# A change to a kernel

A Trainium2 kernel in raw Bass. Each change is traced through the code before it is run; then its result is given, and at the end why.

## The inputs

From the reference program:

~~~python
kernel_name = 'mk_conv_preact_d4_conv_nchw16_r2_c6fa05'
~~~

The reference program's inputs, by name, type and shape:

~~~text
x: float32 [8, 16, 112, 112]
L0_conv_w_qkv: float32 [48, 16]
L0_conv_w_proj: float32 [16, 16]
L0_conv_b_proj: float32 [16]
L0_conv_rel_pos_h: float32 [7, 1]
L0_conv_rel_pos_w: float32 [7, 1]
L1_conv_weight: float32 [16, 144]
L2_conv_W: float32 [4, 4, 48, 48, 3, 3]
L2_conv_b: float32 [4, 4, 48]
L3_conv_weight_int8: float32 [16, 16, 3, 3]
L3_conv_scale_weight: float32 [16]
L3_conv_bias: float32 [16]
~~~

## The kernel

This version passes the check below. Parts that the changes do not touch are left out, as marked.

~~~python
import numpy as np
import concourse.bass as bass
from concourse import mybir
from contextlib import ExitStack
FP32 = mybir.dt.float32
BF16 = mybir.dt.bfloat16
ALU = mybir.AluOpType
ACT = mybir.ActivationFunctionType
AX = mybir.AxisListType
B, CH, H, W = 8, 16, 112, 112
PW = 4
WPX = PW * PW
BLK = 8
BROWS = H // 4
XW = W // 2
BP = BLK * CH
WROWS = BROWS // PW
CHUNK = PW * XW
NWIN = XW // PW
SUBS = 2
SW = NWIN // SUBS
NSUB = WROWS * SUBS
G = H // 2
HG = G // 2
XP = W + 2
EPS = 1e-5
COLS, ROWS = 4, 4
RIGHT, UP, DOWN = 0, 1, 2
NQ = 4
QG = G // NQ
QX = W // NQ
QN = QG * QX
def cell_outs(col, row):
    if col == COLS - 1:
        return [RIGHT] if row == ROWS - 1 else [DOWN]
    return {0: [DOWN, RIGHT], ROWS - 1: [UP, RIGHT]}.get(row, [DOWN, UP, RIGHT])
def has_pair(col, row):
    return col > 0
def has_single(col, row):
    return col == 0 or 0 < row < ROWS - 1
CELLS = [(c, r) for c in range(COLS) for r in range(ROWS)]
LAST = (COLS - 1, ROWS - 1)
HALF_OF = {(0, 0): 1, (0, 1): 0, (0, 2): 1, (1, 0): 2, (1, 1): 0, (2, 0): 1, (2, 1): 0, (3, 0): 1, (3, 1): 0}
INPUT = ("input", 2)
def out_place(col, row, out):
    if out == RIGHT:
        return ("pair", row, 0)
    if out == UP:
        return ("pair", row - 1, 1)
    return ("half", HALF_OF[col, row]) if (col, row) in HALF_OF else ("pair", 3, 1)
def in_places(col, row):
    if col == 0:
        return [INPUT if row == 0 else out_place(0, row - 1, DOWN)]
    got = [("pair", row, 0), ("pair", row, 1)]
    return got + ([out_place(col, row - 1, DOWN)] if has_single(col, row) else [])
def single_place(col, row):
    return in_places(col, row)[-1]
def strips_of(col, row, u):
    return (u, u + 2) if has_single(col, row) else (2 * u, 2 * u + 1)
BODY = [((2, 2), 1), ((3, 0), 1), ((2, 3), 1), ((3, 1), 1), ((0, 0), 0), ((3, 2), 1), ((0, 1), 0), ((3, 3), 1),
        ((0, 2), 0), ((1, 0), 0), ((0, 3), 0), ((1, 1), 0), ((1, 2), 0), ((2, 0), 0), ((1, 3), 0), ((2, 1), 0)]
EARLY_BODY = [x for x in BODY if not x[1]]
LATE_BODY = [x for x in BODY if x[1]]
def units_of(body):
    return [(cell, o, u) for cell, late in body for o in cell_outs(*cell) for u in range(2)]
UNITS_F, UNITS, UNITS_L = units_of(EARLY_BODY), units_of(BODY), units_of(LATE_BODY)
NF, NB, NL = len(UNITS_F), len(UNITS), len(UNITS_L)
NS = NF + (B - 1) * NB + NL
def body_of(m):
    return (EARLY_BODY if m < 0 else LATE_BODY if m == B - 1 else BODY) if isinstance(m, int) else BODY
def units_in(m):
    return units_of(body_of(m))
def unit_base(m):
    return 0 if isinstance(m, int) and m < 0 else m * NB + NF
def n_dmas(key):
    return 2 if key[0] == "pair" else 6
def count_halos():
    n = {}
    need = {}
    def wrote(m, what, key):
        n[key] = n.get(key, 0) + n_dmas(key)
        need[m, what] = [(key, n[key])]
    for m in range(-1, B):
        if m < B - 1:
            wrote(m, "conv1", INPUT)
            wrote(m, "input", INPUT)
        for (cell, late) in body_of(m):
            need[m, cell] = [(key, n[key]) for key in in_places(*cell)]
# ... lines 89 to 92 left out
    return need
HALOS = count_halos()
def halo_values(m, what):
    if isinstance(m, int):
        return [(key, 16 * v) for key, v in HALOS[m, what]]
    got = []
    for (key, v), (_, v1) in zip(HALOS[0, what], HALOS[1, what]):
        for j in range(B - 2):
            assert (key, v + j * (v1 - v)) in HALOS[j, what]
        got.append((key, m * (16 * (v1 - v)) + 16 * v))
    return got
PE_FIRST = {0: [("qkv", 0, 0), ("conv1", 0, 0), ("conv1", 1, 0), ("mean2", 0, 0), ("var2", 0, 0), ("qkv", 1, 0)],
            5: [("proj", 0, 0), ("qkv", 2, 0)], 12: [("proj", 1, 0), ("qkv", 3, 0)],
            19: [("proj", 2, 0), ("qkv", 4, 0)], 26: [("proj", 3, 0), ("qkv", 5, 0)],
            30: [("proj", 4, 0), ("qkv", 6, 0)], 35: [("proj", 5, 0)], 40: [("proj", 6, 0)],
            41: [("mean1", 0, 0)], 42: [("var1", 0, 0), ("mean0", 0, 1)], 43: [("var0", 0, 1)],
            45: [("qkv", 0, 1)], 46: [("conv1", 0, 1)], 47: [("conv1", 1, 1)], 48: [("mean2", 0, 1)],
            49: [("var2", 0, 1)]}
PE_MID = {0: [("qkv", 1, 0)], 4: [("proj", 0, 0), ("qkv", 2, 0)], 10: [("proj", 1, 0), ("qkv", 3, 0)],
          27: [("proj", 2, 0), ("qkv", 4, 0)], 43: [("proj", 3, 0), ("qkv", 5, 0)],
          48: [("proj", 4, 0), ("qkv", 6, 0)], 52: [("proj", 5, 0)], 57: [("proj", 6, 0)], 58: [("mean1", 0, 0)],
          59: [("var1", 0, 0), ("mean0", 0, 1)], 60: [("var0", 0, 1)], 62: [("qkv", 0, 1)],
          63: [("conv1", 0, 1)], 64: [("conv1", 1, 1)], 65: [("mean2", 0, 1)], 66: [("var2", 0, 1)]}
PE_BEFORE = {0: [("qkv", 1, 0)], 4: [("proj", 0, 0), ("qkv", 2, 0)], 10: [("proj", 1, 0), ("qkv", 3, 0)],
             27: [("proj", 2, 0), ("qkv", 4, 0)], 43: [("proj", 3, 0), ("qkv", 5, 0)],
             48: [("proj", 4, 0), ("qkv", 6, 0)], 52: [("proj", 5, 0)], 57: [("proj", 6, 0)],
             58: [("mean1", 0, 0)], 59: [("var1", 0, 0)], 63: [("conv1", 0, 1), ("conv1", 1, 1)],
             64: [("mean2", 0, 1)], 65: [("var2", 0, 1)]}
ACT_FIRST = {0: [("qkv", 0, 0), ("exp", 0, 0), ("qkv", 1, 0), ("exp", 1, 0)], 3: [("exp", 2, 0)],
             5: [("qkv", 2, 0)], 6: [("exp", 3, 0)], 9: [("exp", 4, 0)], 11: [("qkv", 3, 0)],
             12: [("exp", 5, 0)], 16: [("exp", 6, 0)], 19: [("qkv", 4, 0), ("exp", 7, 0)], 23: [("exp", 8, 0)],
             26: [("qkv", 5, 0), ("exp", 9, 0)], 28: [("exp", 10, 0)], 30: [("qkv", 6, 0), ("exp", 11, 0)],
             33: [("exp", 12, 0)], 35: [("exp", 13, 0)], 45: [("qkv", 0, 1)], 46: [("exp", 0, 1)]}
ACT_MID = {0: [("qkv", 1, 0), ("exp", 1, 0)], 2: [("exp", 2, 0)], 4: [("qkv", 2, 0), ("exp", 3, 0)],
           7: [("exp", 4, 0)], 10: [("qkv", 3, 0)], 11: [("exp", 5, 0)], 19: [("exp", 6, 0)],
           26: [("qkv", 4, 0)], 27: [("exp", 7, 0)], 38: [("exp", 8, 0)], 43: [("qkv", 5, 0), ("exp", 9, 0)],
           45: [("exp", 10, 0)], 48: [("qkv", 6, 0), ("exp", 11, 0)], 50: [("exp", 12, 0)], 53: [("exp", 13, 0)],
           62: [("qkv", 0, 1)], 63: [("exp", 0, 1)]}
ACT_BEFORE = {0: [("qkv", 1, 0), ("exp", 1, 0)], 2: [("exp", 2, 0)], 4: [("qkv", 2, 0), ("exp", 3, 0)],
              7: [("exp", 4, 0)], 10: [("qkv", 3, 0)], 11: [("exp", 5, 0)], 19: [("exp", 6, 0)],
              26: [("qkv", 4, 0)], 27: [("exp", 7, 0)], 38: [("exp", 8, 0)], 43: [("qkv", 5, 0), ("exp", 9, 0)],
              45: [("exp", 10, 0)], 48: [("qkv", 6, 0), ("exp", 11, 0)], 50: [("exp", 12, 0)],
              53: [("exp", 13, 0)]}
SP_FIRST = {0: ["input"], 6: ["xb"], 40: ["xa"], 44: ["conv1"]}
SP_MID = {0: ["input"], 4: ["xb"], 34: ["x3"], 52: ["xa"], 60: ["conv1"]}
SP_BEFORE = {0: ["input"], 4: ["xb"], 34: ["x3"], 60: ["conv1"]}
SP_LATE = {0: ["input"], 34: ["x3"]}
SP_LAST = {NL - 4: ["last"]}
SHARED_MID, SHARED_LATE, SHARED_LAST = [(0, 0), (0, 1), (0, 2), (0, 3)], [(0, 0), (0, 1), (0, 2), (0, 3)], []
def shared_in(m):
    return {-1: [], B - 2: SHARED_LATE, B - 1: SHARED_LAST}.get(m, SHARED_MID) if isinstance(m, int) else SHARED_MID
def n_shared(m, end):
    return sum(cell in shared_in(m) for cell, _, _ in units_in(m)[:end])
def vec_value(m, k):
    per = sum(cell in SHARED_MID for cell, _, _ in UNITS)
    if not isinstance(m, int):
        return m * per + n_shared(m, k + 1)
    return max(min(m, B - 2), 0) * per + (n_shared(B - 2, NB) if m == B - 1 else 0) + n_shared(m, k + 1)
def sides(m, first, mid, before, late={}, last={}):
    return {-1: first, B - 3: before, B - 2: late, B - 1: last}.get(m, mid) if isinstance(m, int) else mid
W_PAIR, W_SINGLE, _n = {}, {}, 0
for _c in CELLS:
    for _o in cell_outs(*_c):
        for _has, _at in ((has_pair, W_PAIR), (has_single, W_SINGLE)):
            if _has(*_c):
                _at[_c, _o] = _n
                _n += 3 * 32
W_ALL = _n
def conv_block(nc, x, wqkv, wproj, bproj, rel_bias, w1, wc, bc, w3, sw3, b3, g_all, ident, out):
    ctx = ExitStack()
    with ctx:
        def sb(name, shape, dt=FP32):
            return ctx.enter_context(nc.sbuf_tensor(name, shape, dt))
        def sem(name):
            return ctx.enter_context(nc.semaphore(name))
        x3_dram = nc.dram_tensor("x3_scratch", [B, 128, QG * W], FP32, kind="Internal").ap()
        prm_dram = nc.dram_tensor("prm_scratch", [2, B * 2 * CH], FP32, kind="Internal").ap()
        amax_dram = nc.dram_tensor("amax_scratch", [128], FP32, kind="Internal").ap()
        P = [sb(f"pair{r}", [128, G, XP]) for r in range(ROWS)]
        S = [sb(f"half{k}", [128, HG, XP]) for k in range(3)]
# ... lines 173 to 183 left out
        XA = sb("x_block", [BP, BROWS * XW])
        XB = sb("stream0", [128, QG, W])
        QKV = sb("qkv", [BP, 2, 3, CHUNK])
        E = sb("scores", [BP, 2, SW, WPX * WPX])
# ... lines 188 to 198 left out
        all3 = sb("meanvar3_all", [128, 4, B])
        nm0 = sb("norm0", [BP, 4])
        nm1 = sb("norm1", [128, 4])
        nm2 = sb("norm2", [128, 4])
# ... lines 203 to 209 left out
        conv_ps = ctx.enter_context(nc.psum_tensor("conv_banks", [128, 4, 512], FP32))
        side_ps = ctx.enter_context(nc.psum_tensor("side_banks", [128, 3, 512], FP32))
        stat_ps = ctx.enter_context(nc.psum_tensor("stat_bank", [128, 512], FP32))
        relw = E[:, 0, 0, :]
        def stat(k):
            return stat_ps[:, CHUNK + 16 * k:CHUNK + 16 * (k + 1)]
        proj_ps = stat_ps[:, 0:CHUNK]
        E_LEN = SW * WPX * WPX
# ... lines 218 to 221 left out
        def row_max(m):
            return m[:].unsqueeze(2).to_broadcast([BP, SW * WPX, WPX])
        def first_sum(kind, j):
            return conv_ps[0:BP, 2 * (kind == "num") + j % 2, 0:SW * WPX]
        flat = [t[:].rearrange("p g x -> p (g x)") for t in (*P, *S)]
        XF = [flat[t][:, 0:G * W] for t in range(2)]
        VF = flat[2]
        Q = [flat[3].bitcast(BF16)[:, t * G * XP:(t + 1) * G * XP].rearrange("p (g x) -> p g x", g=G)
             for t in range(2)]
        QH = [flat[4 + t].bitcast(BF16).rearrange("p (g x) -> p g x", g=G) for t in range(2)]
# ... lines 232 to 292 left out
        out_stored = sem("out_stored")
        def wait_halos(eng, m, what, kinds=("pair", "half", "input")):
            for key, value in halo_values(m, what):
                if key[0] in kinds:
                    eng.wait_ge(halo[key], value)
        def unit_banks(k):
            return 2 * (k % 2)
# ... lines 300 to 322 left out
        def send_half(eng, key):
            T, s = S[key[1]], halo[key]
            for at in (0, 64):
                eng.dma_start(T[at + 32:at + 48, 1:HG], T[at + 16:at + 32, 0:HG - 1]).then_inc(s, 16)
                eng.dma_start(T[at + 48:at + 64, 0:HG - 1], T[at:at + 16, 1:HG]).then_inc(s, 16)
            eng.dma_start(T[96:112, 0], T[16:32, HG - 1]).then_inc(s, 16)
            eng.dma_start(T[48:64, HG - 1], T[64:80, 0]).then_inc(s, 16)
        block = ctx.enter_context(nc.Block())
        @block.sync
        def _(sp):
            def load_x(i):
                if not (isinstance(i, int) and i == 0):
                    sp.wait_ge(xn_ready, i * WROWS)
                for h in range(2):
                    for g in range(NQ):
                        at = 64 * h + 16 * g
                        sp.dma_start(XA[at:at + 16].rearrange("p (y w) -> p y w", w=XW),
                                     x[i][:, BROWS * g:BROWS * (g + 1), XW * h:XW * (h + 1)]).then_inc(x_in, 16)
            def load_xb(i):
                if not (isinstance(i, int) and i == 0):
                    sp.wait_ge(added1, i * NQ)
                for q in range(NQ):
                    for r in range(2):
                        at = 32 * q + 16 * r
                        sp.dma_start(XB[at:at + 16], x[i].rearrange("c (q g r) w -> q r c g w", q=NQ, r=2)[q, r]
                                     ).then_inc(xb_in, 16)
            def send_pair(key):
                T, own, s = P[key[1]], 32 * key[2], halo[key]
                at = 64 + own
                sp.dma_start(T[at:at + 16, 1:G], T[own + 16:own + 32, 0:G - 1]).then_inc(s, 16)
                sp.dma_start(T[at + 16:at + 32, 0:G - 1], T[own:own + 16, 1:G]).then_inc(s, 16)
            def send_input(i, which):
                sp.wait_ge(c_ready, i * 2 * NQ + (which + 1) * NQ)
                send_half(sp, INPUT)
            def side_step(m, kind):
                if kind == "xb":
                    load_xb(m + 2)
                elif kind == "xa":
                    load_x(m + 3)
                elif kind == "x3":
                    store_x3(m)
                elif kind == "conv1":
                    send_input(m + 2, 0)
                elif kind == "input":
                    send_input(m + 1, 1)
                elif kind == "last":
                    sp.wait_ge(conv_done, NS - 4)
                    sp.sem_inc(sp_held, 1)
                    sp.wait_ge(x3_stored, (B - 1) * 16)
                    load_last(0, 0, 4)
                    load_last(1, 4, B - 1)
            def store_x3(i):
                sp.wait_ge(finished, i + 1)
                sp.dma_start(x3_dram[i], X2[:].rearrange("p g w -> p (g w)")).then_inc(x3_stored, 16)
            def load_last(t, first, end):
                for i in range(first, end):
                    o = 32 * (i % 4)
                    sp.dma_start(XF[t][o:o + 32].rearrange("p (q n) -> p q n", q=NQ),
                                 x3_dram[i].rearrange("(q p) n -> p q n", q=NQ)).then_inc(xf_in[t], 16)
            def body(m):
                for k, (cell, o, u) in enumerate(units_in(m)):
                    for kind in sides(m, SP_FIRST, SP_MID, SP_BEFORE, SP_LATE, SP_LAST).get(k, []):
                        side_step(m, kind)
                    if u == 1 and cell != LAST:
                        sp.wait_ge(relu_done, unit_base(m) + k + 1)
                        if cell in shared_in(m):
                            sp.sem_inc(sp_held, 1)
                            sp.wait_ge(vec_relu_done, vec_value(m, k))
                        key = out_place(*cell, o)
                        send_half(sp, key) if key[0] == "half" else send_pair(key)
            load_x(0)
            for dst, src in ((ga[:], g_all), (wq_sb[:], wqkv), (relb[:], rel_bias[0].partition_broadcast(BP)),
                             (relw, rel_bias[1].partition_broadcast(BP)), (wp_sb[:], wproj),
                             (bp_sb[:], bproj), (w_c1[:], w1), (b_cell[:], bc),
                             (swF[:, 0:1], sw3), (swF[:, 1:2], b3), (eye, ident)):
                sp.dma_start(dst, src).then_inc(consts_in, 16)
            sp.dma_start(w_all[:], wc).then_inc(w_in, 16)
            load_xb(0)
            load_x(1)
            sp.wait_ge(zeroed, N_ZERO)
            send_input(0, 0)
            body(-1)
            with sp.Fori(0, B - 3) as m:
# ... lines 406 to 410 left out
            sp.dma_start(w3f, w3).then_inc(w3_in, 16)
            store_x3(B - 1)
            sp.wait_ge(x3_stored, B * 16)
            load_last(1, B - 1, B)
# ... lines 415 to 425 left out
            for t in range(2):
                for h in range(2):
                    sp.wait_ge(q_ready, t * NQ + (HG // 14 + 1 if h == 0 else NQ))
                    lo, hi = h * HG, (h + 1) * HG
                    top, bot = max(lo, 1), min(hi, G - 1)
                    for o in range(0, 128, 32):
                        sp.dma_start(QH[t][o:o + 16, top:hi, :], Q[t][o + 16:o + 32, top - 1:hi - 1, :]
# ... lines 433 to 447 left out
        def _(pool):
            pool.memset(minus_half[:], -0.5).then_inc(half_set, 1)
            pool.wait_ge(half_set, 1)
            def clear(ap, counted, n):
                if n:
                    pool.wait_ge(counted, n)
                pool.memset(ap, 0.0).then_inc(counted, 1)
                return n + 1
            def rstd(i, k, nm, n):
                p = nm.shape[0]
                s = norm_sems[k]
                pool.wait_ge(s["base_ready"], i + 1)
                nc.gpsimd.tensor_tensor(nm[:, 2], nm[:, 1], minus_half[0:p, 0:n],
                                        ALU.pow).then_inc(s["rstd_done"], 1)
            def rstd_of(i, k):
                rstd(i, k, (nm0, nm1, nm2)[k][:].rearrange("p (k n) -> p k n", n=1), 1)
            rstd_of(0, 0)
            n = 0
# ... lines 466 to 494 left out
        def _(act):
            def side_step(m, kind, k):
                i = m + 2
                if kind == "qkv":
                    act.wait_ge(qkv_done, i * WROWS + k + 1)
                    if isinstance(m, int) and m == -2:
                        act.wait_ge(first_weighted, SUBS * max(k - 1, 0))
                    else:
                        act.wait_ge(att_ready, i * NSUB + SUBS * max(k - 1, 0))
                    nc.scalar.activation(QKV[:, k % 2], side_ps[0:BP, :, 0:CHUNK], ACT.Copy
                                         ).then_inc(qkv_ready, 1)
                else:
                    act.wait_ge(scores_ready, i * NSUB + k + 1)
                    e = first_E[k % 4] if isinstance(m, int) and m == -2 else E[:, k % 2]
                    nc.scalar.activation(e, e, ACT.Exp).then_inc(exp_done, 1)
            def empty(m, k, cell, o, u):
                act.wait_ge(conv_done, unit_base(m) + k + (2 if cell == LAST and u == 0 else 1))
                if (cell, o, u) == ((0, 3), RIGHT, 0) and not (isinstance(m, int) and m < 0):
                    act.wait_ge(added, m + 1)
                if cell == LAST:
                    n = unit_banks(k)
                    bias = 3 * CELLS.index(cell) + o
                    dst = P[3][:, 1:1 + QG, 1 + 2 * QX * u:1 + 2 * QX * (u + 1)].rearrange("p g (b j) -> p b g j", j=QX)
                    src = conv_ps[:, n:n + 2, 0:QN].rearrange("p b (g j) -> p b g j", j=QX)
                    nc.scalar.activation(dst, src, ACT.Relu, bias=b_cell[:, bias:bias + 1]).then_inc(relu_done, 1)
                    return
                for dst, src, b_ap in unit_operands(k, cell, o, u, range(2 if cell in shared_in(m) else NQ)):
                    done = nc.scalar.activation(dst, src, ACT.Relu, bias=b_ap)
                done.then_inc(relu_done, 1)
            def body(m):
                for k, (cell, o, u) in enumerate(units_in(m)):
                    for kind, j, d in sides(m, ACT_FIRST, ACT_MID, ACT_BEFORE).get(k, []):
                        side_step(m + d, kind, j)
                    empty(m, k, cell, o, u)
            act.wait_ge(consts_in, N_CONST * 16)
            side_step(-2, "qkv", 0)
            for j in range(NSUB):
                if j % SUBS == SUBS - 1 and j + 1 < NSUB:
                    side_step(-2, "qkv", (j + 1) // SUBS)
                side_step(-2, "exp", j)
            act.wait_ge(zeroed, N_ZERO)
            body(-1)
# ... lines 537 to 555 left out
        def _(pe):
            def mean_step(i, k, mv, gmat, p, n=1):
                s = norm_sems[k]
                pe.wait_ge(s["meanvar_ready"], i + 1)
                nc.tensor.matmul(stat(k)[0:p, 0:n], gmat, mv[:, 0:n], start=True, stop=True).then_inc(s["mean_done"], 1)
            def var_step(i, k, mv, gmat, p, n=1):
                s = norm_sems[k]
                pe.wait_ge(s["spread_ready"], i + 1)
                nc.tensor.matmul(stat(k)[0:p, 0:2 * n], gmat, mv[:, 0:2 * n], start=True, stop=True
                                 ).then_inc(s["var_done"], 1)
            def conv1(i, attending, half):
                if half == 0:
                    wait_halos(pe, i - 1, "conv1")
                    pe.wait_ge(qkv_ready, (i + 1) * WROWS + attending)
                else:
# ... lines 571 to 581 left out
                done.then_inc(conv1_done, 1)
            def side_step(m, kind, k):
                i = m + 2
                if kind == "mean0":
                    if not (isinstance(i, int) and i == 0):
                        pe.wait_ge(norm_sems[1]["spread_ready"], i)
                        pe.sem_inc(pe_held, 1)
                    mean_step(i, 0, mv0, ga[:], BP)
                elif kind == "var0":
                    if not (isinstance(i, int) and i == 0):
                        pe.wait_ge(norm_sems[1]["base_ready"], i)
                        pe.sem_inc(pe_held, 1)
                    var_step(i, 0, mv0, ga[:], BP)
                elif kind == "mean1":
                    mean_step(i, 1, mv1, ga[:], BP)
                elif kind == "var1":
                    var_step(i, 1, mv1, ga[:], 128)
                elif kind == "mean2":
                    mean_step(m + 1, 2, mv2, ga[:], 128)
                elif kind == "var2":
                    var_step(m + 1, 2, mv2, ga[:], 128)
                elif kind == "conv1":
                    conv1(m + 1, 0 if isinstance(m, int) and m == B - 2 else 1, k)
                elif kind == "qkv":
                    pe.wait_ge(xn_ready, i * WROWS + k + 1)
                    pe.wait_ge(qkv_ready, i * WROWS + k)
                    if k and not (isinstance(m, int) and m == -2):
                        pe.wait_ge(added1, (m + 2) * NQ)
                    rhs = att[:, k % 3, :].rearrange("p (i w j) -> p w i j", i=PW, j=PW)
                    for o in range(3):
                        done = nc.tensor.matmul(side_ps[0:BP, o, 0:CHUNK], wq_sb[:, o, :], rhs, start=True, stop=True)
                    done.then_inc(qkv_done, 1)
                else:
                    pe.wait_ge(att_ready, i * NSUB + SUBS * (k + 1))
                    if not (isinstance(i, int) and i == 0 and k == 0):
                        pe.wait_ge(x1_ready, i * WROWS + k)
                    rhs = att[:, k % 3].rearrange("p (w g r j) -> p r g w j", g=2, r=2, j=PW)
                    for h in range(2):
                        dst = proj_ps.rearrange("p (g x) -> p g x", g=2)[:, :, XW * h:XW * (h + 1)]
                        for r in range(2):
                            done = nc.tensor.matmul(dst, wp_sb[:, h, r], rhs[:, r], start=r == 0, stop=r == 1)
                    done.then_inc(proj_done, 1)
            def conv_unit(m, k, cell, o, u, first):
# ... lines 625 to 655 left out
                T = S[single_place(*cell)[1]] if single else None
# ... lines 657 to 665 left out
            def body(m):
                seen = None
                for k, (cell, o, u) in enumerate(units_in(m)):
                    for kind, j, d in sides(m, PE_FIRST, PE_MID, PE_BEFORE).get(k, []):
                        side_step(m + d, kind, j)
                    if cell == (0, 0) and cell != seen:
                        wait_halos(pe, m, "input")
                    conv_unit(m, k, cell, o, u, cell != seen).then_inc(conv_done, 1)
                    seen = cell
            pe.wait_ge(consts_in, N_CONST * 16)
            def first_sums(kind, j, done_sem):
                e = first_E[j % 4].rearrange("p w (a b) -> p (w a) b", b=WPX)
                for b in range(WPX):
                    done = nc.tensor.matmul(first_sum(kind, j), eye, e[:, :, b], start=b == 0, stop=b == WPX - 1)
                done.then_inc(done_sem, 1)
            side_step(-2, "mean0", 0)
            side_step(-2, "var0", 0)
            side_step(-2, "qkv", 0)
            def first_den(j):
                pe.wait_ge(exp_done, j + 1)
                if j >= 2:
                    pe.wait_ge(att_ready, j - 1)
                first_sums("den", j, first_den_done)
            side_step(-2, "qkv", 1)
            first_den(0)
            for j in range(NSUB):
                if j % SUBS == 1 and j > SUBS:
                    side_step(-2, "proj", (j - 3) // SUBS)
                if j % SUBS == 1 and (j + 3) // SUBS < WROWS:
                    side_step(-2, "qkv", (j + 3) // SUBS)
                if j + 1 < NSUB:
                    first_den(j + 1)
# ... lines 698 to 700 left out
                first_sums("num", j, first_num_done)
            side_step(-2, "proj", WROWS - 1)
            side_step(-2, "mean1", 0)
            side_step(-2, "var1", 0)
            side_step(-1, "mean0", 0)
            side_step(-1, "var0", 0)
            pe.wait_ge(zeroed, N_ZERO)
            pe.wait_ge(w_in, 16)
# ... lines 709 to 732 left out
        def _(dve):
            class Chain:
                def __init__(self, s, per_image):
                    self.s, self.per, self.n, self.i = s, per_image, 0, 0
                def start(self, i):
                    self.i, self.n = i, 0
                def inc(self, ins):
                    self.n += 1
                    return ins.then_inc(self.s, 1)
                def wait(self):
                    dve.wait_ge(self.s, self.i * self.per + self.n)
                def hold(self):
                    self.wait()
                    dve.sem_inc(held, 1)
                def end(self):
                    assert self.n == self.per, self.n
            side = Chain(side_chain, SIDE_CHAIN)
            second = Chain(conv1_chain, CONV1_CHAIN)
            first = Chain(first_chain, 0)
            main_ = Chain(main_chain, MAIN_CHAIN)
            last = Chain(last_chain, 0)
            def centre(i, k, ch, mv, dev, n=1):
                s = norm_sems[k]
                p = mv.shape[0]
                dve.wait_ge(s["mean_done"], i + 1)
                ch.inc(nc.vector.tensor_tensor(dev, mv[:, 0:n], stat(k)[0:p, 0:n], ALU.subtract))
                ch.wait()
                ch.inc(nc.vector.tensor_tensor(dev, dev, dev, ALU.mult))
                ch.wait()
                nc.vector.tensor_tensor(mv[:, n:2 * n], mv[:, n:2 * n], dev, ALU.add).then_inc(s["spread_ready"], 1)
            def spread(i, k, ch, nm, n=1):
                s = norm_sems[k]
                po = nm.shape[0]
                dve.wait_ge(s["var_done"], i + 1)
                ch.inc(nc.vector.tensor_copy(nm[:, 0:n], stat(k)[0:po, 0:n]))
                nc.vector.tensor_scalar(nm[:, n:2 * n], stat(k)[0:po, n:2 * n], EPS, None, ALU.add
                                        ).then_inc(s["base_ready"], 1)
                dve.wait_ge(s["rstd_done"], i + 1)
                ch.wait()
                nc.vector.scalar_tensor_tensor(nm[:, 3 * n:4 * n], nm[:, 0:n], -1.0, nm[:, 2 * n:3 * n],
                                               ALU.mult, ALU.mult).then_inc(s["norm_ready"], 1)
            def norm(i, k, ch, mv, dev, nm, n=1):
                centre(i, k, ch, mv, dev, n)
                spread(i, k, ch, nm, n)
            def block_stats(k, rows, st, mv, ch):
                for c in range(NQ):
                    ch.inc(nc.vector.bn_stats(st[:, c, :], rows[:, c * QN:(c + 1) * QN]))
                ch.hold()
                nc.vector.bn_aggr(mv[:], st[:].rearrange("p c k -> p (c k)")).then_inc(norm_sems[k]["meanvar_ready"], 1)
            def normalise_chunk(i, k):
                if k == 0:
                    dve.wait_ge(norm_sems[0]["norm_ready"], i + 1)
                    dve.sem_inc(held, 1)
                dve.wait_ge(proj_done, i * WROWS + max(k - 2, 0))
                nc.vector.tensor_scalar(att[:, k % 3], XA[:, k * CHUNK:(k + 1) * CHUNK], nm0[:, 2:3], nm0[:, 3:4],
                                        ALU.mult, ALU.add).then_inc(xn_ready, 1)
            def normalise_stream(n, nm, i, last_read=None):
                X = (XB, X1)[n - 1]
                dve.wait_ge(norm_sems[n]["norm_ready"], i + 1)
                if n == 1 and last_read is not None:
                    dve.sem_inc(held, 1)
                    dve.wait_ge(conv_done, last_read)
                for q in range(NQ):
                    at = slice(32 * q, 32 * q + 32)
                    h, lo = q // 2, QG * (q % 2)
                    nc.vector.tensor_scalar(S[INPUT[1]][64 * h:64 * h + 32, lo:lo + QG, 1:W + 1], X[at], nm[at, 2:3],
                                            nm[at, 3:4], ALU.mult, ALU.add).then_inc(c_ready, 1)
            def empty(m, cells):
                for k, (cell, o, u) in enumerate(units_in(m)):
                    if cell not in cells:
                        continue
                    dve.wait_ge(conv_done, unit_base(m) + k + 1)
                    for dst, src, b_ap in unit_operands(k, cell, o, u, range(2, NQ)):
                        done = nc.vector.tensor_scalar(dst, src, b_ap, 0.0, ALU.add, ALU.max)
                    done.then_inc(vec_relu_done, 1)
            def products(i, j, ch, e):
# ... lines 809 to 820 left out
            def scores(i, j, ch, e, m):
                ea = e.rearrange("p w (a b) -> p (w a) b", a=WPX)
                products(i, j, ch, e)
                dve.wait_ge(scores_ready, i * NSUB + j)
                ch.inc(nc.vector.tensor_reduce(m[:], ea, AX.X, ALU.max))
                ch.wait()
                nc.vector.tensor_tensor(ea, ea, row_max(m), ALU.subtract).then_inc(scores_ready, 1)
            def weigh(i, j):
                k, s = divmod(j, SUBS)
                lo, hi = s * SW * WPX, (s + 1) * SW * WPX
                e = E[:, j % 2]
                ea = e.rearrange("p w (a b) -> p (w a) b", a=WPX)
                e4 = e.rearrange("p w (a b) -> p w a b", a=WPX)
                v = QKV[:, k % 2, 2, lo:hi].rearrange("p (w a) -> p w a", a=WPX).unsqueeze(2).to_broadcast([BP, SW, WPX, WPX])
                dve.wait_ge(att_ready, i * NSUB + j)
                dve.wait_ge(exp_done, i * NSUB + j + 1)
                side.inc(nc.vector.tensor_reduce(den[:], ea, AX.X, ALU.add))
                side.wait()
                side.inc(nc.vector.tensor_tensor(e4, e4, v, ALU.mult))
                side.inc(nc.vector.reciprocal(den[:], den[:]))
                side.wait()
                side.inc(nc.vector.tensor_reduce(mx[:], ea, AX.X, ALU.add))
                side.wait()
                nc.vector.tensor_tensor(att[:, k % 3, lo:hi], mx[:], den[:], ALU.mult).then_inc(att_ready, 1)
            def residual(i, k):
                dve.wait_ge(proj_done, i * WROWS + k + 1)
                if k == 0:
                    dve.sem_inc(held, 1)
                    dve.wait_ge(xb_in, (i + 1) * N_LOAD * 16)
                rows = XB[:].rearrange("p g w -> p (g w)")[:, k * CHUNK:(k + 1) * CHUNK]
                nc.vector.scalar_tensor_tensor(rows, proj_ps, bp_sb[:, 0:1], rows, ALU.add, ALU.add
                                               ).then_inc(x1_ready, 1)
            def stream_stats(ch, X, st):
                rows = X[:].rearrange("p g w -> p (g w)")
                for c in range(NQ):
                    ch.inc(nc.vector.bn_stats(st[:, c, :], rows[:, c * QN:(c + 1) * QN]))
            def first_weigh(j):
                k, s = divmod(j, SUBS)
                lo, hi = s * SW * WPX, (s + 1) * SW * WPX
                e4 = first_E[j % 4].rearrange("p w (a b) -> p w a b", a=WPX)
                v = QKV[:, k % 2, 2, lo:hi].rearrange("p (w a) -> p w a", a=WPX).unsqueeze(2).to_broadcast([BP, SW, WPX, WPX])
                dve.wait_ge(first_den_done, j + 1)
                nc.vector.tensor_tensor(e4, e4, v, ALU.mult).then_inc(first_weighted, 1)
            def first_divide(j):
                k, s = divmod(j, SUBS)
                lo, hi = s * SW * WPX, (s + 1) * SW * WPX
                if j:
                    dve.wait_ge(att_ready, j)
                first.inc(nc.vector.reciprocal(den[:], first_sum("den", j)))
                dve.wait_ge(first_num_done, j + 1)
                first.wait()
                nc.vector.tensor_tensor(att[:, k % 3, lo:hi], first_sum("num", j), den[:], ALU.mult).then_inc(att_ready, 1)
            def first_attention():
                first.start(0)
                dve.wait_ge(x_in, N_LOAD * 16)
                block_stats(0, XA[:], st0, mv0, first)
                norm(0, 0, first, mv0, nm0[:, 3:4], nm0)
                for j in range(NSUB + 2):
                    if j < NSUB:
# ... lines 880 to 886 left out
                    if j >= 3:
                        first_divide(j - 3)
                    if j >= 6 and j % SUBS == 0:
                        residual(0, (j - 6) // SUBS)
                residual(0, WROWS - 2)
                first_divide(NSUB - 1)
                turn(0, first, None, True)
            def turn(i, ch, last_read, more):
                residual(i, WROWS - 1)
                dve.wait_ge(x1_ready, (i + 1) * WROWS)
                block_stats(1, XB[:].rearrange("p g w -> p (g w)"), st1, mv1, ch)
                if more:
                    dve.wait_ge(x_in, (i + 2) * N_LOAD * 16)
                    block_stats(0, XA[:], st0, mv0, ch)
                centre(i, 1, ch, mv1, dev1[:])
                if more:
                    centre(i + 1, 0, ch, mv0, nm0[:, 3:4])
                spread(i, 1, ch, nm1)
                normalise_stream(1, nm1, i, last_read)
                if more:
                    spread(i + 1, 0, ch, nm0)
                    normalise_chunk(i + 1, 0)
            def add_conv1(i):
                second.start(i)
                for xq in range(NQ):
                    dve.wait_ge(conv1_done, i * 2 + xq // 2 + 1)
                    cols = slice(QX * xq, QX * (xq + 1))
                    src = side_ps[:, xq % 3, 0:QN].rearrange("p (g j) -> p g j", j=QX)
                    nc.vector.tensor_tensor(X1[:, :, cols], src, XB[:, :, cols], ALU.add).then_inc(added1, 1)
                dve.wait_ge(added1, (i + 1) * NQ)
                stream_stats(second, X1, st2)
                second.hold()
                nc.vector.bn_aggr(mv2[:], st2[:].rearrange("p c k -> p (c k)")
                                  ).then_inc(norm_sems[2]["meanvar_ready"], 1)
                norm(i, 2, second, mv2, nm2[:, 3:4], nm2)
                normalise_stream(2, nm2, i)
                second.end()
            def finish(m, i):
                main_.start(i)
                dve.wait_ge(moved, i + 1)
                dve.sem_inc(held, 1)
                dve.wait_ge(relu_done, unit_base(m) + 1 + units_in(m).index((LAST, RIGHT, 1)))
                nc.vector.tensor_tensor(X2[:], P[3][:, 1:1 + QG, 1:W + 1], X2[:], ALU.add).then_inc(added, 1)
                dve.wait_ge(added, i + 1)
                stream_stats(main_, X2, st3)
                rows = X2[:].rearrange("p g w -> p (g w)")
                main_.inc(nc.vector.tensor_reduce(cur3[:, 2:3], rows, AX.X, ALU.max))
                nc.vector.tensor_reduce(cur3[:, 3:4], rows, AX.X, ALU.min).then_inc(finished, 1)
                main_.hold()
                main_.inc(nc.vector.bn_aggr(cur3[:, 0:2], st3[:].rearrange("p c k -> p (c k)")))
                main_.wait()
                dve.wait_ge(finished, i + 1)
                main_.inc(nc.vector.tensor_copy(all3[:, :, bass.ds(i, 1)], cur3[:].unsqueeze(2)))
                main_.end()
            def move_stream(i):
                if not (isinstance(i, int) and i == 0):
                    dve.wait_ge(x3_stored, i * 16)
                nc.vector.tensor_copy(X2[:], X1[:]).then_inc(moved, 1)
            def body(m):
                early, late = isinstance(m, int) and m < 0, isinstance(m, int) and m >= B - 2
                if late:
                    if m < B - 1:
                        add_conv1(m + 1)
                        empty(m, SHARED_LATE[:-1])
                        finish(m, m)
                        empty(m, SHARED_LATE[-1:])
                        move_stream(m + 1)
                    else:
                        empty(m, SHARED_LAST)
                        finish(m, m)
                    return
                i = m + 2
                side.start(i - 1)
                scores(i, 0, side, E[:, 0], mx)
                add_conv1(m + 1)
                for j in range(NSUB):
                    if j % SUBS == 0 and j // SUBS + 1 < WROWS:
                        normalise_chunk(i, j // SUBS + 1)
                    if j + 1 < NSUB:
                        scores(i, j + 1, side, E[:, (j + 1) % 2], mx)
                    weigh(i, j)
                    if not early:
                        if 4 <= j < 8:
                            empty(m, SHARED_MID[j - 4:j - 3])
                        if j == 6:
                            finish(m, m)
                    if j == 9:
                        move_stream(m + 1)
                    if j > SUBS and j % SUBS == 1:
                        residual(i, j // SUBS - 1)
                last_read = unit_base(m) + 1 + units_in(m).index(((1, 1), RIGHT, 1))
                more = not (isinstance(m, int) and m == B - 3)
                turn(i, side, last_read, more)
                if more:
                    side.end()
            dve.wait_ge(consts_in, N_CONST * 16)
            nc.vector.tensor_tensor(relb[:], relb[:], relw, ALU.add).then_inc(relb_ready, 1)
            dve.wait_ge(relb_ready, 1)
            first_attention()
            body(-1)
            with dve.Fori(0, B - 3) as m:
                body(m)
            body(B - 3)
            body(B - 2)
            body(B - 1)
            dve.wait_ge(main_chain, B * MAIN_CHAIN)
            last.start(0)
            f3 = all3[:].rearrange("p k b -> p (k b)")
            n3 = nm3[:].rearrange("p k b -> p (k b)")
            nc.vector.tensor_copy(nm3[:, 0, :], all3[:, 0, :]).then_inc(norm_sems[3]["meanvar_ready"], 1)
            norm(0, 3, last, f3[:, 0:2 * B], ext[:, 1, :], n3, B)
            dve.wait_ge(norm_sems[3]["norm_ready"], 1)
            rstd3, shift3 = nm3[:, 2, :], nm3[:, 3, :]
            for k in range(2):
                last.inc(nc.vector.tensor_tensor(ext[:, k, :], all3[:, 2 + k, :], rstd3, ALU.mult))
            last.wait()
            for k in range(2):
                last.inc(nc.vector.tensor_tensor(ext[:, k, :], ext[:, k, :], shift3, ALU.add))
            last.wait()
            last.inc(nc.vector.scalar_tensor_tensor(ext[:, 0, :], ext[:, 1, :], -1.0, ext[:, 0, :], ALU.mult, ALU.max))
            last.wait()
            nc.vector.tensor_reduce(amx[:], ext[:, 0, :], AX.X, ALU.max).then_inc(amax_ready, 1)
            dve.wait_ge(w3_in, 16)
            dve.wait_ge(conv_done, NS)
            nc.vector.tensor_copy(w3b, w3f).then_inc(w3_ready, 1)
            dve.wait_ge(prm_in, 9 * 16)
            last.inc(nc.vector.tensor_reduce(scF[:, 0:1], amaxF, AX.X, ALU.max))
            last.wait()
            last.inc(nc.vector.tensor_scalar(scF[:, 0:1], scF[:, 0:1], 2.0 ** -7, None, ALU.mult))
            last.wait()
            last.inc(nc.vector.reciprocal(scF[:, 1:2], scF[:, 0:1]))
            last.inc(nc.vector.tensor_tensor(scF[:, 6:7], scF[:, 0:1], swF[:, 0:1], ALU.mult))
            last.wait()
            last.inc(nc.vector.tensor_scalar(scF[:, 2:4], prmF[:, 0, :], scF[:, 1:2], None, ALU.mult))
            last.inc(nc.vector.tensor_scalar(scF[:, 4:6], prmF[:, 1, :], scF[:, 1:2], None, ALU.mult))
            last.wait()
            nc.vector.tensor_copy(scF[:, 7:8], scF[:, 6:7]).then_inc(scales_ready, 1)
            dve.wait_ge(q_zeroed, N_QZERO)
            for t in range(2):
                for c in range(NQ):
                    v = VF[:, c * 14 * W:(c + 1) * 14 * W]
                    dve.wait_ge(v_ready, t * NQ + c + 1)
                    last.inc(nc.vector.tensor_scalar(v, v, 127.0, -127.0, ALU.min, ALU.max))
                    last.wait()
                    nc.vector.tensor_scalar(Q[t][:, 14 * c:14 * (c + 1), 1:W + 1], v.rearrange("p (g w) -> p g w", w=W),
                                            ROUND, ROUND, ALU.add, ALU.subtract).then_inc(q_ready, 1)
# ... lines 1033 to 1037 left out
N_CONST = 11
N_LOAD = 2 * NQ
N_ZERO = 5 * ROWS + 3 * 3
N_QZERO = 8
ROUND = 1.5 * 2.0 ** 23
SIDE_CHAIN = 2 * (NQ + 3) + NSUB * 7
CONV1_CHAIN = NQ + 3
MAIN_CHAIN = NQ + 3
def _stationary(w, out, chans, kx, kind):
    lhs = np.zeros((128, 32), w.dtype)
    for blk in range(8):
        half, grp, s = (blk // 4, blk // 2 % 2, blk % 2) if kind == "pair" else (blk // 2 % 2, 0, blk % 2)
        ri = (-1, 2)[s] if half else s
        ch = 16 * chans[grp]
        for ro in range(2):
            ky = ri - ro + 1
            if 0 <= ky < 3:
                lhs[16 * blk:16 * blk + 16, 16 * ro:16 * ro + 16] = w[16 * out:16 * out + 16, ch:ch + 16, ky, kx].T
    return lhs
def _arrays(a):
# ... lines 1058 to 1074 left out
    for kind, at in (("pair", W_PAIR), ("single", W_SINGLE)):
        for (cell, o), m in at.items():
# ... lines 1077 to 1079 left out
    bc = np.tile(a["L2_conv_b"].reshape(len(CELLS) * 3, CH).T, (8, 1))
# ... lines 1081 to 1093 left out
    g_all = np.tile(same, (BLK, BLK)) / (2 * BLK)
    return {
        "x": x, "wqkv": wqkv, "wproj": wproj, "bproj": np.tile(a["L0_conv_b_proj"], BLK)[:, None],
        "rel_bias": rel, "w1": w1s, "wc": wc, "bc": bc, "w3": w3.reshape(128, -1),
        "sw3": np.tile(a["L3_conv_scale_weight"], 8)[:, None], "b3": np.tile(a["L3_conv_bias"], 8)[:, None],
# ... lines 1099 to 1101 left out
def kernel(**inputs):
# ... lines 1103 to 1108 left out
    args = [nc.dram_tensor(n, v.shape, mybir.dt.from_np(v.dtype), kind="ExternalInput").ap()
            for n, v in arrays.items()]
    args.append(nc.dram_tensor("out_dram", (B, CH, H, W), FP32, kind="ExternalOutput").ap())
# ... lines 1112 to 1115 left out
~~~

## The check

Each version is built for the chip and then run in the instruction-level simulator with its race detector on. The run must end, and the outputs must be finite and agree with the reference within bounds. A version can fail by a data race, a semaphore race, a deadlock, NaN or inf, wrong values, a read of memory that it has not written, or a refusal by the build. The simulator fills memory that was never written with NaN and refuses most reads of bytes that still belong to an earlier tile.

## Change 1, to the kernel above

~~~diff
--- before.py
+++ after.py
@@ -57,7 +57,7 @@
     return in_places(col, row)[-1]
 def strips_of(col, row, u):
     return (u, u + 2) if has_single(col, row) else (2 * u, 2 * u + 1)
-BODY = [((2, 2), 1), ((3, 0), 1), ((2, 3), 1), ((3, 1), 1), ((0, 0), 0), ((3, 2), 1), ((0, 1), 0), ((3, 3), 1),
+BODY = [((3, 0), 1), ((2, 2), 1), ((3, 1), 1), ((2, 3), 1), ((0, 0), 0), ((3, 2), 1), ((0, 1), 0), ((3, 3), 1),
         ((0, 2), 0), ((1, 0), 0), ((0, 3), 0), ((1, 1), 0), ((1, 2), 0), ((2, 0), 0), ((1, 3), 0), ((2, 1), 0)]
 EARLY_BODY = [x for x in BODY if not x[1]]
 LATE_BODY = [x for x in BODY if x[1]]
@@ -108,46 +108,49 @@
             41: [("mean1", 0, 0)], 42: [("var1", 0, 0), ("mean0", 0, 1)], 43: [("var0", 0, 1)],
             45: [("qkv", 0, 1)], 46: [("conv1", 0, 1)], 47: [("conv1", 1, 1)], 48: [("mean2", 0, 1)],
             49: [("var2", 0, 1)]}
-PE_MID = {0: [("qkv", 1, 0)], 4: [("proj", 0, 0), ("qkv", 2, 0)], 10: [("proj", 1, 0), ("qkv", 3, 0)],
-          27: [("proj", 2, 0), ("qkv", 4, 0)], 43: [("proj", 3, 0), ("qkv", 5, 0)],
-          48: [("proj", 4, 0), ("qkv", 6, 0)], 52: [("proj", 5, 0)], 57: [("proj", 6, 0)], 58: [("mean1", 0, 0)],
-          59: [("var1", 0, 0), ("mean0", 0, 1)], 60: [("var0", 0, 1)], 62: [("qkv", 0, 1)],
-          63: [("conv1", 0, 1)], 64: [("conv1", 1, 1)], 65: [("mean2", 0, 1)], 66: [("var2", 0, 1)]}
-PE_BEFORE = {0: [("qkv", 1, 0)], 4: [("proj", 0, 0), ("qkv", 2, 0)], 10: [("proj", 1, 0), ("qkv", 3, 0)],
-             27: [("proj", 2, 0), ("qkv", 4, 0)], 43: [("proj", 3, 0), ("qkv", 5, 0)],
-             48: [("proj", 4, 0), ("qkv", 6, 0)], 52: [("proj", 5, 0)], 57: [("proj", 6, 0)],
-             58: [("mean1", 0, 0)], 59: [("var1", 0, 0)], 63: [("conv1", 0, 1), ("conv1", 1, 1)],
-             64: [("mean2", 0, 1)], 65: [("var2", 0, 1)]}
+PE_MID = {0: [("var2", 0, 0)], 2: [("qkv", 1, 0)], 7: [("proj", 0, 0), ("qkv", 2, 0)],
+          12: [("proj", 1, 0), ("qkv", 3, 0)], 27: [("proj", 2, 0), ("qkv", 4, 0)],
+          44: [("proj", 3, 0), ("qkv", 5, 0)], 49: [("proj", 4, 0), ("qkv", 6, 0)], 54: [("proj", 5, 0)],
+          59: [("proj", 6, 0)], 60: [("mean1", 0, 0)], 61: [("var1", 0, 0), ("mean0", 0, 1)],
+          62: [("var0", 0, 1)], 64: [("qkv", 0, 1)], 65: [("conv1", 0, 1)], 66: [("conv1", 1, 1)],
+          67: [("mean2", 0, 1)]}
+PE_BEFORE = {0: [("var2", 0, 0)], 2: [("qkv", 1, 0)], 7: [("proj", 0, 0), ("qkv", 2, 0)],
+             12: [("proj", 1, 0), ("qkv", 3, 0)], 27: [("proj", 2, 0), ("qkv", 4, 0)],
+             44: [("proj", 3, 0), ("qkv", 5, 0)], 49: [("proj", 4, 0), ("qkv", 6, 0)], 54: [("proj", 5, 0)],
+             59: [("proj", 6, 0)], 60: [("mean1", 0, 0)], 61: [("var1", 0, 0)],
+             64: [("conv1", 0, 1), ("conv1", 1, 1)], 65: [("mean2", 0, 1)], 66: [("var2", 0, 1)]}
 ACT_FIRST = {0: [("qkv", 0, 0), ("exp", 0, 0), ("qkv", 1, 0), ("exp", 1, 0)], 3: [("exp", 2, 0)],
              5: [("qkv", 2, 0)], 6: [("exp", 3, 0)], 9: [("exp", 4, 0)], 11: [("qkv", 3, 0)],
-             12: [("exp", 5, 0)], 16: [("exp", 6, 0)], 19: [("qkv", 4, 0), ("exp", 7, 0)], 23: [("exp", 8, 0)],
+             13: [("exp", 5, 0)], 16: [("exp", 6, 0)], 19: [("qkv", 4, 0), ("exp", 7, 0)], 23: [("exp", 8, 0)],
              26: [("qkv", 5, 0), ("exp", 9, 0)], 28: [("exp", 10, 0)], 30: [("qkv", 6, 0), ("exp", 11, 0)],
              33: [("exp", 12, 0)], 35: [("exp", 13, 0)], 45: [("qkv", 0, 1)], 46: [("exp", 0, 1)]}
-ACT_MID = {0: [("qkv", 1, 0), ("exp", 1, 0)], 2: [("exp", 2, 0)], 4: [("qkv", 2, 0), ("exp", 3, 0)],
-           7: [("exp", 4, 0)], 10: [("qkv", 3, 0)], 11: [("exp", 5, 0)], 19: [("exp", 6, 0)],
-           26: [("qkv", 4, 0)], 27: [("exp", 7, 0)], 38: [("exp", 8, 0)], 43: [("qkv", 5, 0), ("exp", 9, 0)],
-           45: [("exp", 10, 0)], 48: [("qkv", 6, 0), ("exp", 11, 0)], 50: [("exp", 12, 0)], 53: [("exp", 13, 0)],
-           62: [("qkv", 0, 1)], 63: [("exp", 0, 1)]}
-ACT_BEFORE = {0: [("qkv", 1, 0), ("exp", 1, 0)], 2: [("exp", 2, 0)], 4: [("qkv", 2, 0), ("exp", 3, 0)],
-              7: [("exp", 4, 0)], 10: [("qkv", 3, 0)], 11: [("exp", 5, 0)], 19: [("exp", 6, 0)],
-              26: [("qkv", 4, 0)], 27: [("exp", 7, 0)], 38: [("exp", 8, 0)], 43: [("qkv", 5, 0), ("exp", 9, 0)],
-              45: [("exp", 10, 0)], 48: [("qkv", 6, 0), ("exp", 11, 0)], 50: [("exp", 12, 0)],
-              53: [("exp", 13, 0)]}
-SP_FIRST = {0: ["input"], 6: ["xb"], 40: ["xa"], 44: ["conv1"]}
-SP_MID = {0: ["input"], 4: ["xb"], 34: ["x3"], 52: ["xa"], 60: ["conv1"]}
-SP_BEFORE = {0: ["input"], 4: ["xb"], 34: ["x3"], 60: ["conv1"]}
-SP_LATE = {0: ["input"], 34: ["x3"]}
-SP_LAST = {NL - 4: ["last"]}
-SHARED_MID, SHARED_LATE, SHARED_LAST = [(0, 0), (0, 1), (0, 2), (0, 3)], [(0, 0), (0, 1), (0, 2), (0, 3)], []
+ACT_MID = {2: [("qkv", 1, 0), ("exp", 1, 0)], 5: [("exp", 2, 0)], 7: [("qkv", 2, 0), ("exp", 3, 0)],
+           9: [("exp", 4, 0)], 12: [("qkv", 3, 0), ("exp", 5, 0)], 19: [("exp", 6, 0)], 26: [("qkv", 4, 0)],
+           27: [("exp", 7, 0)], 38: [("exp", 8, 0)], 44: [("qkv", 5, 0), ("exp", 9, 0)], 47: [("exp", 10, 0)],
+           49: [("qkv", 6, 0), ("exp", 11, 0)], 51: [("exp", 12, 0)], 54: [("exp", 13, 0)], 64: [("qkv", 0, 1)],
+           65: [("exp", 0, 1)]}
+ACT_BEFORE = {2: [("qkv", 1, 0), ("exp", 1, 0)], 5: [("exp", 2, 0)], 7: [("qkv", 2, 0), ("exp", 3, 0)],
+              9: [("exp", 4, 0)], 12: [("qkv", 3, 0), ("exp", 5, 0)], 19: [("exp", 6, 0)], 26: [("qkv", 4, 0)],
+              27: [("exp", 7, 0)], 38: [("exp", 8, 0)], 44: [("qkv", 5, 0), ("exp", 9, 0)], 47: [("exp", 10, 0)],
+              49: [("qkv", 6, 0), ("exp", 11, 0)], 51: [("exp", 12, 0)], 54: [("exp", 13, 0)]}
+SP_FIRST = {1: [("xb", 1), ("input", 0)], 30: [("xa", 2)], 44: [("conv1", 1)], 47: [("xb", 2)],
+            49: [("input", 1)]}
+SP_MID = {35: [("x3", -1)], 48: [("xa", 2)], 63: [("conv1", 1)], 66: [("xb", 2)], 67: [("input", 1)]}
+SP_BEFORE = {35: [("x3", -1)], 62: [("conv1", 1)], 67: [("input", 1)]}
+SP_LATE = {35: [("x3", -1)]}
+SP_LAST = {NL - 4: [("last", 0)]}
+SHARED_FIRST, SHARED_MID, SHARED_LATE, SHARED_LAST = [], [(0, 0), (0, 1), (0, 2), (0, 3)], [(0, 0), (0, 1), (0, 2), (0, 3)], [(3, 0), (2, 2), (3, 1), (2, 3), (3, 2)]
 def shared_in(m):
-    return {-1: [], B - 2: SHARED_LATE, B - 1: SHARED_LAST}.get(m, SHARED_MID) if isinstance(m, int) else SHARED_MID
+    return {-1: SHARED_FIRST, B - 2: SHARED_LATE, B - 1: SHARED_LAST}.get(m, SHARED_MID) if isinstance(m, int) else SHARED_MID
 def n_shared(m, end):
     return sum(cell in shared_in(m) for cell, _, _ in units_in(m)[:end])
 def vec_value(m, k):
-    per = sum(cell in SHARED_MID for cell, _, _ in UNITS)
+    ahead, per = n_shared(-1, NF), sum(cell in SHARED_MID for cell, _, _ in UNITS)
     if not isinstance(m, int):
-        return m * per + n_shared(m, k + 1)
-    return max(min(m, B - 2), 0) * per + (n_shared(B - 2, NB) if m == B - 1 else 0) + n_shared(m, k + 1)
+        return m * per + ahead + n_shared(m, k + 1)
+    if m < 0:
+        return n_shared(m, k + 1)
+    return ahead + min(m, B - 2) * per + (n_shared(B - 2, NB) if m == B - 1 else 0) + n_shared(m, k + 1)
 def sides(m, first, mid, before, late={}, last={}):
     return {-1: first, B - 3: before, B - 2: late, B - 1: last}.get(m, mid) if isinstance(m, int) else mid
 W_PAIR, W_SINGLE, _n = {}, {}, 0
@@ -354,17 +357,18 @@
             def send_input(i, which):
                 sp.wait_ge(c_ready, i * 2 * NQ + (which + 1) * NQ)
                 send_half(sp, INPUT)
-            def side_step(m, kind):
+            def side_step(m, kind, d):
+                i = m + 1 + d
                 if kind == "xb":
-                    load_xb(m + 2)
+                    load_xb(i)
                 elif kind == "xa":
-                    load_x(m + 3)
+                    load_x(i)
+                elif kind == "conv1":
+                    send_input(i, 0)
+                elif kind == "input":
+                    send_input(i, 1)
                 elif kind == "x3":
-                    store_x3(m)
-                elif kind == "conv1":
-                    send_input(m + 2, 0)
-                elif kind == "input":
-                    send_input(m + 1, 1)
+                    store_x3(i)
                 elif kind == "last":
                     sp.wait_ge(conv_done, NS - 4)
                     sp.sem_inc(sp_held, 1)
@@ -381,8 +385,8 @@
                                  x3_dram[i].rearrange("(q p) n -> p q n", q=NQ)).then_inc(xf_in[t], 16)
             def body(m):
                 for k, (cell, o, u) in enumerate(units_in(m)):
-                    for kind in sides(m, SP_FIRST, SP_MID, SP_BEFORE, SP_LATE, SP_LAST).get(k, []):
-                        side_step(m, kind)
+                    for kind, d in sides(m, SP_FIRST, SP_MID, SP_BEFORE, SP_LATE, SP_LAST).get(k, []):
+                        side_step(m, kind, d)
                     if u == 1 and cell != LAST:
                         sp.wait_ge(relu_done, unit_base(m) + k + 1)
                         if cell in shared_in(m):
@@ -902,9 +906,10 @@
                 if more:
                     centre(i + 1, 0, ch, mv0, nm0[:, 3:4])
                 spread(i, 1, ch, nm1)
+                if more:
+                    spread(i + 1, 0, ch, nm0)
                 normalise_stream(1, nm1, i, last_read)
                 if more:
-                    spread(i + 1, 0, ch, nm0)
                     normalise_chunk(i + 1, 0)
             def add_conv1(i):
                 second.start(i)
@@ -964,12 +969,17 @@
                         normalise_chunk(i, j // SUBS + 1)
                     if j + 1 < NSUB:
                         scores(i, j + 1, side, E[:, (j + 1) % 2], mx)
+                    if not early and j == 7:
+                        empty(m, [(0, 3)])
                     weigh(i, j)
-                    if not early:
-                        if 4 <= j < 8:
-                            empty(m, SHARED_MID[j - 4:j - 3])
-                        if j == 6:
-                            finish(m, m)
+                    if not early and j == 4:
+                        empty(m, [(0, 0)])
+                    if not early and j == 5:
+                        empty(m, [(0, 1)])
+                    if not early and j == 6:
+                        empty(m, [(0, 2)])
+                    if not early and j == 6:
+                        finish(m, m)
                     if j == 9:
                         move_stream(m + 1)
                     if j > SUBS and j % SUBS == 1:
~~~

### Trace

1. Hunks in order.
- `BODY`: (3,0),(2,2),(3,1),(2,3) replace (2,2),(3,0),(2,3),(3,1). Touches unit numbers, pair and half buffers, halo counts.
- `PE_MID`, `PE_BEFORE`: side steps move. `var2` leaves slot 66 of `PE_MID` and appears at slot 0 with d=0 in both tables. `PE_FIRST` is context only.
- `ACT_*`: exp and qkv slots move.
- `SP_*`: entries become (kind, d). `xb` and `input` move to the end of the preceding body.
- `SHARED_FIRST` (empty) is new, and `SHARED_LAST` holds five cells. `vec_value` gains `ahead`. Touches `vec_relu_done`, `sp_held`.
- SP `side_step` and its caller take d.
- `turn`: norm 0's `spread` runs before `normalise_stream(1)`.
- DVE `body`: `empty` for (0,3) moves before `weigh(7)`.

2. Unit numbers. The new BODY gives (3,0) 0-1, (2,2) 2-7, (3,1) 8-9, (2,3) 10-13, (0,0) 14-17, (3,2) 18-19, (0,1) 20-25, (3,3) 26-27, (0,2) 28-33, (1,0) 34-37, (0,3) 38-41, (1,1) 42-47, (1,2) 48-53, (2,0) 54-57, (1,3) 58-61, (2,1) 62-67. So NB=68, NF=50, NL=18.

3. Does the reorder clobber a half? (3,0) writes half 1, last read by (2,1) of the preceding body. Its relu waits `conv_done` past those units. (3,1) writes half 0 after (2,2) read it. (2,3) needs pair (3,1) from (2,2) DOWN, which still comes earlier. (0,0) rewrites half 1 after (3,1). Each buffer keeps its write-then-read sequence.

4. SP indices, with i = m+1+d. First trip, m=-1: slot 1 gives `load_xb(1)` and `send_input(0,1)`, slot 30 `load_x(2)`, slot 44 `send_input(1,0)`, slot 47 `load_xb(2)`, slot 49 `send_input(1,1)`. Middle trip: `store_x3(m)`, `load_x(m+3)`, `send_input(m+2,0)`, `load_xb(m+3)`, `send_input(m+2,1)`. At m=B-3 the inputs are for image 7. The series are 0..7 without gap or repeat, so the INPUT halo counts hold.

5. Can SP at slot 66 or 67 deadlock? `load_xb(m+3)` needs `added1` = 4(m+3), from `add_conv1(m+2)` in DVE's next body. That needs conv1 at PE slots 65/66, whose halos SP sends at 63. `send_input(m+2,1)` needs `var2` for image m+2, at slot 0 of PE's next body, before conv unit 0. Units 66 and 67 belong to (2,1), whose inputs were sent before 62. No cycle appears.

6. SP slot 30 at m=-1: `xn_ready` >= 14 needs chunk 6 of image 1 at DVE j=10. This takes `proj` 3 at PE slot 26 and exp 9 at ACT slot 26. Units up to 29 need only earlier sends. It closes.

7. DVE `empty` against ACT. At j=7, (0,3) needs ACT past slot 38, where exp 8 waits `scores_ready` 9. `scores(i, j + 1, ...)` at j=7 supplies it before the `empty`. At j=5, exp 6 on ACT slot 19 has its scores from the same iteration. ACT slot 26 waits qkv 4, issued at PE slot 27 before unit 27; this needs `normalise_chunk` 4 at the start of j=6. All meet.

8. `vec_value`: `ahead`=0 and per=20. For m=B-1 the base is 6·20 plus 20, then five cells' 16 units. DVE `empty(m, SHARED_LAST)` makes exactly those 16 increments in unit order, before `finish`. `unit_operands` and part of `conv_unit` are left out, so their bank waits cannot be checked.

9. `turn`: spread 1, then spread 0, keeps the base_ready order. Spread 0 needs `var0` at slot 62, which waits only on norm 1's `base_ready`. The last `normalise_chunk` use of `nm0` is behind the projections. It closes.

10. `var2` counts. The handler is `var_step(m + 1, 2, mv2, ga[:], 128)` with m already shifted by d. Which image does each call serve?
- PE_FIRST slot 0, d=0, m=-1: image 0.
- PE_FIRST slot 49, `("var2", 0, 1)`: side_step(0), image 1.
- PE_MID at m=0, slot 0, `("var2", 0, 0)`: side_step(0), image 1 again.
- PE_MID at m=1, slot 0: image 2; mean2 for it was at m=0, slot 67.
- PE_BEFORE m=5: slot 0 image 6, slot 66 image 7.
Image 1 is served twice, giving nine increments of norm 2's `var_done` for eight images. `mean2` is served once each: 0, 1 from PE_FIRST, 2..6 from slot 67, 7 from slot 65.

11. Does anything hold the repeat? Its only wait is `pe.wait_ge(s["spread_ready"], i + 1)`, at 2, already met for the first copy. It then writes `stat(2)[0:128, 0:2]` with `start=True`. On DVE, `spread(1, 2, ...)` waits `var_done` >= 2, met by the first copy, and reads `stat(k)[0:po, 0:n]` and `stat(k)[0:po, n:2 * n]`. Between the copies PE runs only conv unit 49, (2,1) RIGHT 1. Its cell's halos were awaited at unit 44, and relu ordering comes from ACT. ACT's latest DVE dependency there is exp 0 at slot 46, on `scores(2,0)`, which DVE issues before `add_conv1(1)`. No printed path runs from DVE's two reads to PE's second write.

12. The Trainium skill's PSUM page says a TensorE write and a VectorE read of one bank and quadrant at once collide, and the chip does not arbitrate. Here even the bytes coincide.

13. Consequence for image 2: `var_done` is already 3 from the repeat, so `dve.wait_ge(s["var_done"], i + 1)` with i=2 passes without the real matmul. DVE may read `stat(2)` while it still holds the mean product, racing the true `var2` at slot 0 of body 1. The surplus lasts through all later images, so wrong values could follow too.

14. Ranking: the duplicate in body 0 is met first. It is an unordered PE write against DVE reads of one PSUM address on every schedule in ordering terms. `var_done` is incremented by PE alone, in program order, so a semaphore race is less apt. Wrong values come later. The forecast is a data race on `stat(2)`.

Verdict before the run: it fails with a data race (chance of passing: 4 in 100).

### Result

The version failed with a data race.

~~~text
PsumBankConflict: PSUM bank conflict (core 0): PE WRITE(stat_bank) and the earlier DVE READ(stat_bank) both use PSUM bank 7, partitions 0-31, and nothing orders them: the earlier instruction is DVE instruction #355 and engine PE is only synchronized with DVE instructions through #353.
Prior Instruction I-15147 : DVE TensorScalarPtr out=[dt.float32@norm2_set+1:[[4, 128], [1, 1]]] in=[dt.float32@stat_bank_set+257:[[512, 128], [1, 1]], 0.00001] op0=AluOpType.add reverse0=False op1=AluOpType.bypass reverse1=False apply_transpose=False is_tensor_scalar_addr=False is_scalar_tensor_tensor=False is_tensor_tensor_scan=False negate_second_output=False  update:S[base_ready2]++1
Current Instruction I-5546 :  PE Matmult wait:S[spread_ready2]>=R[PE_tmp_5543] out=[dt.float32@stat_bank_set+256:[[512, 128], [1, 2]]] in=[dt.float32@meanvar2_set:[[2, 128], [1, 2]], dt.float32@g_all_sb_set:[[128, 128], [1, 128]]] start_tensor_calc=True stop_tensor_calc=True tile_size=(128, 128) tile_position=(0, 0)  update:S[var_done2]++1
~~~

## Trying a fix

Steps 10 and 11 found it: Matmult I-5546 is the repeated var2, unordered after DVE #355, whose base_ready2 PE never awaits (synchronized through #353). Slot 0 of PE_MID already serves image 1, so PE_FIRST's stale slot 49 must go, keeping the intended move.

~~~diff
--- before.py
+++ after.py
@@ -107,6 +107,5 @@
             30: [("proj", 4, 0), ("qkv", 6, 0)], 35: [("proj", 5, 0)], 40: [("proj", 6, 0)],
             41: [("mean1", 0, 0)], 42: [("var1", 0, 0), ("mean0", 0, 1)], 43: [("var0", 0, 1)],
-            45: [("qkv", 0, 1)], 46: [("conv1", 0, 1)], 47: [("conv1", 1, 1)], 48: [("mean2", 0, 1)],
-            49: [("var2", 0, 1)]}
+            45: [("qkv", 0, 1)], 46: [("conv1", 0, 1)], 47: [("conv1", 1, 1)], 48: [("mean2", 0, 1)]}
 PE_MID = {0: [("var2", 0, 0)], 2: [("qkv", 1, 0)], 7: [("proj", 0, 0), ("qkv", 2, 0)],
           12: [("proj", 1, 0), ("qkv", 3, 0)], 27: [("proj", 2, 0), ("qkv", 4, 0)],
~~~

Each image 0 to 7 now gets one var2, so var_done counts agree with DVE's waits. SP slot 49 waits for image 1's second normalisation, released by var2 at slot 0 of body 0; that step precedes unit 0 and needs no later send, so no cycle forms. The left-out bank waits and the five shared cells of the last body remain the main risk of a second, hidden fault. Chance of passing: 82 in 100.

The patched version passed the check.

The run confirms that dropping the slot 49 call of `PE_FIRST` clears the race and leaves no other reported fault; the patched version was not run on a chip. It cures the fault: eight `var2` calls remain, one per image. It gives up issuing image 1's statistic before conv unit 49. "Never awaits" in the cause is shown by the message up to that write; beyond it, only for the printed PE lines. The other hunks passed only together.

## Why change 1 failed

A threshold wait orders a repeat only after the increments that it counts. `var_step` waits for `spread_ready`, which precedes DVE's reads in `spread`. Before the change, slot 49 of `PE_FIRST` served image 1 and `PE_MID` began with image 2, so no later copy met those reads. A chip is exposed too: the Trainium skill's PSUM page says such overlaps are not arbitrated and that colliding reads mostly return wrong data.

The trace in hindsight. The forecast was right, and steps 10 and 11 decided it.

Step 9 is false in "which waits only on norm 1's `base_ready`": `var_step` also waits norm 0's `spread_ready`. That adds no cycle, because `centre(i + 1, 0, ...)` precedes both spreads.

Step 11's claim that no path joins the reads to the write partly rested on the left-out `conv_unit`, and the message settles it. Step 8 left the bank waits of `conv_unit` open; the patched version, which keeps `SHARED_LAST`, passed the check, though the lines themselves stay unseen. The stale read of step 13 was not seen in a run. The patched version lacks it, since the extra increment is gone.

To carry over. When a side step moves across a body boundary in per-body schedule tables, list the image each table serves, including the untouched first table. Each image should be served once, because a repeated matmul finds its threshold wait already met and leaves a surplus completion count.
